# A change to a kernel

A Trainium2 kernel in Tile for eight cores. Each change is traced through the code before it is run; then its result is given, and at the end why.

## The inputs

From the reference program:

~~~python
kernel_name = 'mk_seq_preln_d2_jaxref_r8_8dbafa'
~~~

The reference program's inputs, by name, type and shape, before any split over the cores:

~~~text
L0_attn_hidden_states: bfloat16 [16, 512, 128]
L0_attn_w_attn: bfloat16 [384, 128]
L0_attn_b_attn: bfloat16 [384]
L0_attn_w_proj: bfloat16 [128, 128]
L0_attn_b_proj: bfloat16 [128]
L0_ffn_Wg: bfloat16 [128, 8]
L0_ffn_bg: bfloat16 [8]
L0_ffn_W1: bfloat16 [8, 128, 512]
L0_ffn_b1: bfloat16 [8, 512]
L0_ffn_W2: bfloat16 [8, 512, 128]
L0_ffn_b2: bfloat16 [8, 128]
L1_attn_w_Q: bfloat16 [128, 128]
L1_attn_w_K: bfloat16 [128, 128]
L1_attn_w_V: bfloat16 [128, 128]
L1_ffn_w_gate: bfloat16 [352, 128]
L1_ffn_w_up: bfloat16 [352, 128]
L1_ffn_w_down: bfloat16 [128, 352]
~~~

## The kernel

This version passes the check below.

~~~python
import ml_dtypes
import numpy as np
import concourse.bass as bass
from concourse import mybir
BF = mybir.dt.bfloat16
F32 = mybir.dt.float32
FR = mybir.dt.float32r
H16 = mybir.dt.float16
I32 = mybir.dt.int32
ALU = mybir.AluOpType
ACT = mybir.ActivationFunctionType
AX = mybir.AxisListType
NSEQ = 2
T = 512
E = 128
H = 16
NE = 8
FF = 512
IW = 352
EPS = 1e-5
SC = float(8 ** -0.5)
TIE = 1.0 - 2.0 ** -22
MAGIC = 1.5 * 2.0 ** 22
L1SHIFT = 3.0
LIM0 = 8.0 * 76.0 ** 2
LIM1 = 8.0 * 14.0 ** 2
LIM1_MEAN = 8.0 * 3.2 ** 2
WARM0, WARM1, WARM2, WARM3 = 5, 6, 1, 2
def input_shard_spec():
    return {"L0_attn_hidden_states": (("core_a", "core_b", "hbm"), None, None)}
def kernel(tc, ins, outs):
    nc = tc.nc
    out = outs[0]
    V, S, G, PE, SP = nc.vector, nc.scalar, nc.gpsimd, nc.tensor, nc.sync
    ident_np = np.eye(128, dtype=np.float32)
    hm_np = np.zeros((128, 12), np.float32)
    for p in range(128):
        hm_np[p, (p // 8) % 8] = 1.0
        hm_np[p, 8 + (p // 8) % 4] = 1.0
    const_np = np.concatenate([ident_np, hm_np, np.full((128, 4), -0.5, np.float32), np.full((128, 1), -L1SHIFT, np.float32)], axis=1)
    sel_np = np.zeros((128, 3, 128), np.float32)
    for p in range(128):
        for k in range(3):
            sel_np[p, k, 32 * k + p // 8] = 1.0
    const_d = nc.inline_tensor(const_np)
    sel_d = nc.inline_tensor(sel_np.reshape(128, 384).astype(ml_dtypes.bfloat16))
    zero_d = nc.inline_tensor(np.zeros((1, NE * FF // 2), np.float32))
    from contextlib import ExitStack
    with ExitStack() as st:
        cp = st.enter_context(tc.sbuf_pool(name="const", bufs=1))
        wk = st.enter_context(tc.sbuf_pool(name="work", bufs=2))
        pt_pool = st.enter_context(tc.sbuf_pool(name="pt", bufs=4))
        ps_sc = st.enter_context(tc.psum_pool(name="ps_sc", bufs=2))
        ps_o = st.enter_context(tc.psum_pool(name="ps_o", bufs=2))
        ps_m = st.enter_context(tc.psum_pool(name="ps_m", bufs=2))
        st.enter_context(tc.manual_schedule(engines={mybir.EngineType.PE, mybir.EngineType.Activation, mybir.EngineType.Pool}))
        def ct(shape, dt, name):
            return cp.tile(shape, dt, name=name)
        va0 = ct([128, 4, 2, 1088], FR, "va0")
        for kb in range(4):
            eng = (V, G, G, G)[kb]
            eng.memset(va0[:, kb].bitcast(F32), 0.0)
            vk = va0[:, kb].rearrange("p g (h x) -> p g h x", x=136)
            eng.memset(vk[:, 0, :, 64:72].bitcast(F32), 1.0)
            eng.memset(vk[:, 1, :, 0:8].bitcast(F32), 1.0)
        xin = ct([128, NSEQ, 4, E], BF, "xin")
        xd = ins["L0_attn_hidden_states"]
        SP.dma_start(out=xin[:, 0], in_=xd[0].rearrange("(n p) e -> p n e", p=128))
        cst = ct([128, 145], F32, "cst")
        S.dma_start(out=cst[:], in_=const_d[:])
        wa = ct([128, 3, E], BF, "wa")
        S.dma_start(out=wa[:], in_=ins["L0_attn_w_attn"].rearrange("(c p) e -> p c e", p=128))
        wp = ct([128, E], BF, "wp")
        for b in range(2):
            SP.dma_start(out=wp[:, 64 * b:64 * b + 64].rearrange("p (a c) -> p a c", a=2),
                         in_=ins["L0_attn_w_proj"].rearrange("p (a b c) -> p b a c", a=2, b=2)[:, b])
        ba = ct([128, 3], BF, "ba")
        SP.dma_start(out=ba[:], in_=ins["L0_attn_b_attn"].rearrange("(c p) -> p c", p=128))
        bvp = ct([128, 1], BF, "bvp")
        for a in range(2):
            for b in range(2):
                o = 256 + 64 * a + 32 * b
                SP.dma_start(out=bvp[64 * b + 32 * a:64 * b + 32 * a + 32, :],
                             in_=ins["L0_attn_b_attn"][o:o + 32].rearrange("(p o) -> p o", o=1))
        bpb = ct([128, E], BF, "bpb")
        SP.dma_start(out=bpb[:], in_=ins["L0_attn_b_proj"].rearrange("(o e) -> o e", o=1).broadcast_to([128, E]))
        SP.dma_start(out=xin[:, 1], in_=xd[1].rearrange("(n p) e -> p n e", p=128))
        wg = ct([128, NE], BF, "wg")
        SP.dma_start(out=wg[0:127], in_=ins["L0_ffn_Wg"][0:127, :])
        SP.dma_start(out=wg[127:128], in_=ins["L0_ffn_bg"].rearrange("(o x) -> o x", o=1))
        wgr = ct([128, NE], BF, "wgr")
        G.memset(wgr[96:128], 0.0)
        SP.dma_start(out=wgr[0:127], in_=ins["L0_ffn_Wg"][127:128, :].broadcast_to([127, NE]))
        wraw = ct([128, 2 * NE * FF], BF, "wraw")
        w1, w1r = (wraw[:, NE * FF * i:NE * FF * (i + 1)].rearrange("p (x f) -> p x f", x=NE) for i in range(2))
        SP.dma_start(out=w1[0:127], in_=ins["L0_ffn_W1"][:, 0:127, :].rearrange("x d f -> d x f"))
        SP.dma_start(out=w1[127:128], in_=ins["L0_ffn_b1"].rearrange("(o x) f -> o x f", o=1))
        SP.dma_start(out=w1r[127:128].rearrange("p x f -> p (x f)").bitcast(F32), in_=zero_d[:])
        SP.dma_start(out=w1r[0:127], in_=ins["L0_ffn_W1"][:, 127:128, :].rearrange("x d f -> d x f").broadcast_to([127, NE, FF]))
        w2 = ct([128, NE, 4, E], BF, "w2")
        for e in range(NE):
            SP.dma_start(out=w2[:, e], in_=ins["L0_ffn_W2"][e].rearrange("(c p) d -> p c d", p=128))
        b2p = ct([128, E], BF, "b2p")
        G.memset(b2p[:], 0.0)
        SP.dma_start(out=b2p[0:NE, :], in_=ins["L0_ffn_b2"][:, :])
        wqkv1 = ct([128, 3, E], BF, "wqkv1")
        for i, n in enumerate(("w_Q", "w_K", "w_V")):
            SP.dma_start(out=wqkv1[:, i], in_=ins["L1_attn_" + n][:, :])
        wf = ct([128, 1120], BF, "wf")
        G.memset(wf[96:128, IW + 256:IW + 384], 0.0)
        G.memset(wf[96:128, IW + 640:IW + 768], 0.0)
        SP.dma_start(out=wf[:, 0:IW], in_=ins["L1_ffn_w_down"][:, :])
        for k, n in enumerate(("w_gate", "w_up")):
            o = IW + 384 * k
            wd = ins["L1_ffn_" + n]
            SP.dma_start(out=wf[:, o:o + 256].rearrange("p (c e) -> p c e", c=2),
                         in_=wd[0:256, :].rearrange("(c p) e -> p c e", p=128))
            SP.dma_start(out=wf[0:96, o + 256:o + 384], in_=wd[256:352, :])
        idb = ct([128, 128], BF, "idb")
        V.tensor_copy(idb[:], cst[:, 0:128])
        idf = cst[:, 0:128]
        idh = ct([128, 128], H16, "idh")
        V.tensor_copy(idh[:], cst[:, 0:128])
        hm0, hm1 = cst[:, 128:136], cst[:, 136:140]
        mhalf = cst[:, 140:144]
        shift1 = cst[:, 144:145]
        baf = ct([128, 3], F32, "baf")
        V.tensor_copy(baf[:], ba[:])
        selb = ct([128, 3, 128], BF, "selb")
        S.dma_start(out=selb[:].rearrange("p a b -> p (a b)"), in_=sel_d[:])
        oneb = ct([16, 128], BF, "oneb")
        G.memset(oneb[:], 1.0)
        bad = ct([128, 2 * NSEQ], F32, "bad")
        kp0 = ct([16, 8], F32, "kp0")
        G.memset(kp0[:], 0.0)
        junk = ct([128, 512], BF, "junk")
        V.memset(junk[:], 0.0)
        pj = ps_sc.tile([128, 2, 512], F32, name="pj", tag="sc")
        def warm(n, w=512):
            for _ in range(n):
                PE.matmul(pj[:, 0, 0:w], junk[:, 0:128], junk[:, 0:w], start=True, stop=True)
        bkm = ct([128, 8], F32, "bkm")
        V.tensor_scalar(bkm[:], hm0, baf[:, 1:2], None, op0=ALU.mult)
        warm(WARM0)
        pw = ps_m.tile([128, 4, 128], BF, name="pw", tag="m")
        for c in range(3):
            PE.transpose(pw[:, c], wa[:, c], idb[:])
        PE.transpose(pw[:, 3], wp[:], idb[:])
        wT = ct([128, 4, 128], FR, "wT")
        S.activation(wT[:], pw[:], ACT.Copy)
        x_f = ct([128, NSEQ, 4, E], F32, "x_f")
        rst = ct([128, NSEQ, 4, H], F32, "rst")
        vv0 = va0[:].rearrange("p k g (h x) -> p k g h x", x=136)
        def ln_stats(src, nt):
            stt = wk.tile([128, nt, 6], F32, name="stt", tag="stt")
            mv = wk.tile([128, nt, 2], F32, name="mv", tag="mv")
            rs = wk.tile([128, nt], F32, name="rs", tag="rs")
            for t in range(nt):
                V.bn_stats(stt[:, t], src[:, t])
                V.bn_aggr(mv[:, t], stt[:, t])
            G.tensor_scalar(rs[:], mv[:, :, 1], EPS, None, op0=ALU.add)
            G.tensor_tensor(rs[:], rs[:], mhalf[:, 0:nt], op=ALU.pow)
            return mv, rs
        def norm_T(s, src, dt, res, const_col=False, head=False):
            mv, rs = ln_stats(src, 4)
            yield 2
            w = 127 if const_col else E
            xn = wk.tile([128, 4, E], F32 if dt == FR else dt, name="xn", tag="xn")
            if const_col:
                G.memset(xn[:, :, 127:128], 1.0)
            for t in range(4):
                V.tensor_scalar(xn[:, t, 0:w], src[:, t, 0:w], mv[:, t, 0:1], rs[:, t:t + 1],
                                op0=ALU.subtract, op1=ALU.mult)
                if t == 1:
                    yield 3
            if head:
                warm(WARM1)
            pT = ps_m.tile([128, T], F32 if dt == FR else dt, name="pT", tag="m")
            for t in range(4):
                PE.transpose(pT[:, t * 128:(t + 1) * 128], xn[:, t], idf if dt == FR else idh[:])
            xT = wk.tile([128, T], dt, name="xT", tag="xT")
            yield
            if head:
                S.activation(xT[:], pT[:], ACT.Copy)
                warm(WARM2)
            else:
                V.tensor_copy(xT[:], pT[:])
            yield 2
            res["xT"] = xT
        def qkv(s, wq, wkk, wv, dt, res, bq=None, bk=None, act_q=False):
            xT = res["xT"]
            pq = ps_m.tile([128, T], F32, name="pq", tag="m")
            PE.matmul(pq[:], wq, xT[:], start=True, stop=True)
            qT = wk.tile([128, T], dt, name="qT", tag="qT")
            pk = ps_m.tile([128, T], F32, name="pk", tag="m")
            PE.matmul(pk[:], wkk, xT[:], start=True, stop=True)
            yield
            nm = 8 if dt == FR else 4
            km = wk.tile([128, nm, T], dt, name="km", tag="km")
            kT = wk.tile([128, T], dt, name="kT", tag="kT", bufs=1)
            q2 = wk.tile([128, T], BF, name="q2", tag="q2", bufs=1)
            k2 = wk.tile([128, T], BF, name="k2", tag="k2", bufs=1)
            if act_q:
                S.activation(k2[:], pk[:], ACT.Square, bias=bk)
                S.activation(q2[:], pq[:], ACT.Square, bias=bq)
                S.activation(qT[:], pq[:], ACT.Identity, bias=bq)
                V.tensor_scalar(kT[:], pk[:], bk, None, op0=ALU.add)
            elif bq is None:
                V.tensor_copy(kT[:], pk[:])
                V.tensor_copy(qT[:], pq[:])
            else:
                V.tensor_scalar(kT[:], pk[:], bk, None, op0=ALU.add)
                V.tensor_scalar(qT[:], pq[:], bq, None, op0=ALU.add)
            mask = hm0 if dt == FR else hm1
            if not res.get("slow"):
                mk = wk.tile([128, nm], F32, name="mk", tag="mk")
                yield from check(s, 0 if dt == FR else 1, qT, kT, q2, k2, act_q, mk[:], mask)
                mask = mk[:]
            if dt == H16:
                pv = ps_m.tile([128, 4, H, 8], F32, name="pv", tag="m")
                for t in range(4):
                    PE.matmul(pv[:, t], xT[:, t * 128:(t + 1) * 128], wv, start=True, stop=True)
            for v in range(nm):
                V.tensor_scalar(km[:, v], kT[:], mask[:, v:v + 1], None, op0=ALU.mult)
                if v % 2:
                    yield
            if dt == FR:
                res["qkv"] = (qT, km, va0)
            else:
                va = wk.tile([128, 4, H, 9], H16, name="va1", tag="va1")
                G.memset(va[:, :, :, 8:9], 1.0)
                V.tensor_copy(va[:, :, :, 0:8], pv[:])
                yield
                res["qkv"] = (qT, km, va)
        def check(s, layer, qT, kT, q2, k2, squared, mk, mask):
            if not squared:
                for d, a in ((k2, kT), (q2, qT)):
                    for o in (0, 256):
                        G.tensor_tensor(d[:, o:o + 256], a[:, o:o + 256], a[:, o:o + 256], op=ALU.mult)
                        yield 2
            if layer:
                kb = wk.tile([128, 2], F32, name="kb", tag="kb")
                kb2 = wk.tile([128, 1], BF, name="kb2", tag="kb2")
                V.tensor_reduce(kb[:, 0:1], kT[:], axis=AX.X, op=ALU.add)
                V.tensor_scalar(kb[:, 1:2], kb[:, 0:1], (LIM1 / LIM1_MEAN) ** 0.5 / T, None, op0=ALU.mult)
                V.tensor_tensor(kb2[:], kb[:, 1:2], kb[:, 1:2], op=ALU.mult)
            yield 2
            pn = ps_m.tile([128, 4, 128], F32, name="pn", tag="m")
            pf = pn[:].rearrange("p a b -> p (a b)")
            PE.matmul(pf, selb[:, 1], k2[:], start=True, stop=False)
            if layer:
                PE.matmul(pf, selb[:, 2], kb2[:, 0:1].broadcast_to([128, T]), start=False, stop=False)
            PE.matmul(pf, selb[:, 0], q2[:], start=False, stop=True)
            yield
            rm = wk.tile([128, 4], F32, name="rm", tag="rm")
            V.tensor_reduce(rm[:], pn[:], axis=AX.X, op=ALU.max)
            fl = wk.tile([16, 4], BF, name="fl", tag="fl")
            pr = wk.tile([16, 4], F32, name="pr", tag="pr")
            kc = wk.tile([16, 8], F32, name="kc", tag="kc")
            if layer == 0:
                V.tensor_copy(kp0[:, 3:7], rm[32:48])
                V.tensor_tensor(kc[:, 1:7], kp0[:, 1:7], kp0[:, 0:6], op=ALU.max)
                V.tensor_tensor(kc[:, 0:4], kc[:, 3:7], kc[:, 1:5], op=ALU.max)
                V.tensor_tensor(pr[:], rm[0:16], kc[:, 0:4], op=ALU.mult)
                V.tensor_scalar(fl[:], pr[:], LIM0, None, op0=ALU.is_gt)
            else:
                V.tensor_reduce(kc[:, 0:1], rm[0:16], axis=AX.X, op=ALU.max)
                V.tensor_reduce(kc[:, 1:2], rm[32:48], axis=AX.X, op=ALU.max)
                V.tensor_copy(kc[:, 2:3], rm[64:80, 0:1])
                V.tensor_scalar(pr[:, 0:2], kc[:, 1:3], kc[:, 0:1], None, op0=ALU.mult)
                V.tensor_scalar(fl[:, 0:2], pr[:, 0:2], LIM1, None, op0=ALU.is_gt)
            yield 3
            n = 2 if layer else 4
            pc = ps_m.tile([128, 1], F32, name="pc", tag="m")
            for i in range(n):
                PE.matmul(pc[:], oneb[:], fl[:, i:i + 1], start=i == 0, stop=i == n - 1)
            yield
            V.scalar_tensor_tensor(mk, pc[:, 0:1].broadcast_to(list(mask.shape)), 0.5, mask, op0=ALU.is_lt, op1=ALU.mult)
            V.tensor_scalar(bad[:, 2 * layer + s:2 * layer + s + 1], pc[:], 0.5, None, op0=ALU.is_gt)
        def true_max(s, layer, res):
            qT, km, va = res["qkv"]
            ms = wk.tile([128, 4, H], F32, name="ms", tag="ms", bufs=1)
            n = 16 // km.shape[1]
            for qb in range(4):
                w = 128 * (qb + 1) if layer == 0 else T
                for h in range(H):
                    r = slice(128 // n * (h // (16 // n)), 128 // n * (h // (16 // n)) + 128 // n)
                    sc = ps_sc.tile([128, 512], F32, name="scm", tag="sc")
                    PE.matmul(sc[:, 0:w], qT[r, qb * 128:(qb + 1) * 128], km[r, h % (16 // n), 0:w], start=True, stop=True)
                    cp_ = wk.tile([128, T], F32, name="cpm", tag="fxn", bufs=1)
                    V.tensor_copy(cp_[:, 0:w], sc[:, 0:w])
                    if layer == 0:
                        G.affine_select(out=cp_[:, w - 128:w], in_=cp_[:, w - 128:w], pattern=[[-1, 128]],
                                        compare_op=ALU.is_ge, fill=-3e38, base=0, channel_multiplier=1)
                    V.tensor_reduce(ms[:, qb, h:h + 1], cp_[:, 0:w], axis=AX.X, op=ALU.max)
            pm = ps_m.tile([16, T], F32, name="pmx", tag="m")
            for qb in range(4):
                PE.transpose(pm[:, qb * 128:(qb + 1) * 128], ms[:, qb], idf)
            mT = wk.tile([128, T], BF, name="mT", tag="q2", bufs=1)
            V.memset(mT[:], 0.0)
            V.tensor_scalar(mT[0:16], pm[:], -1.0, None, op0=ALU.mult)
            res["mT"] = mT
        def v0(res, g):
            pv = ps_m.tile([128, 4, 8, 8], F32, name="pv0", tag="m")
            for t in range(4):
                PE.matmul(pv[:, t], res["xT"][:, t * 128:(t + 1) * 128],
                          wT[:, 2].rearrange("p (a b c) -> p a b c", a=2, b=2)[:, :, g], start=True, stop=True)
            yield
            V.tensor_copy(vv0[:, :, g, :, 64 * g:64 * g + 8], pv[:])
            res["v%d" % g] = True
            yield
        def score(dst, res, h, kb, lo, hi):
            qT, km, va = res["qkv"]
            mT = res.get("mT")
            n = 16 // km.shape[1]
            r = slice(128 // n * (h // (16 // n)), 128 // n * (h // (16 // n)) + 128 // n)
            PE.matmul(dst, km[r, h % (16 // n), kb * 128:(kb + 1) * 128], qT[r, lo:hi],
                      start=True, stop=mT is None)
            if mT is not None:
                PE.matmul(dst, idb[:, h:h + 1].broadcast_to([128, 128]), mT[:, lo:hi], start=False, stop=True)
        def units0(res, done):
            us = []
            for hf in range(2):
                box = {}
                for v in range(8):
                    for part in ((0, 1) if hf else (1,)):
                        us.append(unit0(res, box, hf, v, part, done if (v % 4, part) == (3, 1) else None))
            return us
        def unit0(res, box, hf, v, part, done):
            q0, c, g, hs = hf * 256, {}, v // 4, (v, 8 + v)
            def sco():
                c["sc"] = sc = ps_sc.tile([128, 2, 512], F32, name="sc", tag="sc")
                if part == 0:
                    for kb in range(2):
                        for j in range(2):
                            score(sc[:, j, kb * 256:kb * 256 + 256], res, hs[j], kb, 256, 512)
                else:
                    for j in range(2):
                        score(sc[:, j, 0:256], res, hs[j], 2 * hf, q0, q0 + 256)
                    for j in range(2):
                        score(sc[:, j, 256:384], res, hs[j], 2 * hf + 1, q0 + 128, q0 + 256)
            def act():
                c["pt"] = pt = pt_pool.tile([128, 2, 512], FR, name="pt0", tag="pt")
                n = 384 if part else 512
                S.activation(pt[:, :, 0:n], c["sc"][:, :, 0:n], ACT.Exp, scale=SC)
                if part:
                    dg = pt[:].rearrange("p j (a b) -> p j a b", b=256)[:, :, :, 0:128]
                    G.affine_select(out=dg, in_=dg, pattern=[[0, 2], [0, 2], [1, 128]],
                                    compare_op=ALU.is_ge, fill=0.0, base=0, channel_multiplier=-1)
            def post():
                va = res["qkv"][2]
                assert res["v%d" % g]
                if "po" not in box:
                    box["po"] = ps_o.tile([128, 2, 256], F32, name="po0", tag="o")
                po, pt = box["po"], c["pt"]
                for j in range(2):
                    h8 = 4 * j + v % 4
                    st_ = lambda kb: va[:, kb, g, h8 * 128:h8 * 128 + 128]
                    first, last = v % 4 == 0 and j == 0, v % 4 == 3 and j == 1
                    if part == 0:
                        for kb in range(2):
                            PE.matmul(po[:, g], st_(kb), pt[:, j, kb * 256:kb * 256 + 256],
                                      start=first and kb == 0, stop=False)
                    else:
                        PE.matmul(po[:, g], st_(2 * hf), pt[:, j, 0:256], start=first and hf == 0, stop=False)
                        PE.matmul(po[:, g, 128:256], st_(2 * hf + 1), pt[:, j, 256:384], start=False, stop=last)
                if done:
                    done(hf, g, box["po"])
            return sco, act, post
        def units1(res, spans, done):
            us = []
            for t0, nt in spans:
                box = {}
                for i, (g, v) in enumerate((g, v) for g in range(2) for v in range(4)):
                    hs = (8 * g + v, 8 * g + 4 + v)
                    for k2 in range(nt):
                        kbs = range(4) if nt == 1 else range(2 * k2, 2 * k2 + 2)
                        ends = (i == 0 and k2 == 0, i == 7 and k2 == nt - 1)
                        us.append(unit1(res, box, t0, nt, hs, kbs, ends, done))
            return us
        def unit1(res, box, t0, nt, hs, kbs, ends, done):
            c, n = {}, 128 * nt
            def sco():
                c["sc"] = sc = ps_sc.tile([128, 2, len(kbs), n], F32, name="sc1", tag="sc")
                for k, kb in enumerate(kbs):
                    for j in range(2):
                        score(sc[:, j, k], res, hs[j], kb, t0 * 128, t0 * 128 + n)
            def act():
                c["pt"] = pt = pt_pool.tile([128, 2, len(kbs), n], H16, name="pt1", tag="pt")
                S.activation(pt[:], c["sc"][:], ACT.Exp, scale=SC, bias=-L1SHIFT)
            def post():
                va = res["qkv"][2]
                if "po" not in box:
                    box["po"] = ps_o.tile([128, nt, H, 9], F32, name="po1", tag="o")
                po, pt = box["po"], c["pt"]
                work = [(j, k, q) for j in range(2) for k in range(len(kbs)) for q in range(nt)]
                for j, k, q in work:
                    PE.matmul(po[:, q, hs[j]], pt[:, j, k, q * 128:(q + 1) * 128], va[:, kbs[k], hs[j]],
                              start=ends[0] and (j, k, q) == work[0], stop=ends[1] and (j, k, q) == work[-1])
                if ends[1]:
                    done(t0, nt, box["po"])
            return sco, act, post
        def units_moe(s, res, done):
            us = []
            for e in range(NE):
                box = {}
                for c2 in range(2):
                    us.append(unit_moe(s, res, box, e, c2, done if (e, c2) == (NE - 1, 1) else None))
            return us
        def unit_moe(s, res, box, e, c2, done):
            c = {}
            def sco():
                c["sc"] = sc = ps_sc.tile([128, 2, T], F32, name="sch", tag="sc")
                for k in range(2):
                    ch = c2 * 2 + k
                    PE.matmul(sc[:, k], w1s[:, e, ch * 128:(ch + 1) * 128], res["xT"][:], start=True, stop=True)
            def act():
                c["h"] = h = wk.tile([128, 2, T], H16, name="hT", tag="hT", bufs=4)
                S.activation(h[:], c["sc"][:], ACT.Gelu)
            def post():
                if "py" not in box:
                    box["py"] = ps_o.tile([128, 4, E], F32, name="py", tag="o")
                py = box["py"]
                for t in range(4):
                    for k in range(2):
                        PE.matmul(py[:, t], c["h"][:, k, t * 128:(t + 1) * 128], w2[:, e, 2 * c2 + k],
                                  start=(c2, t, k) == (0, 0, 0), stop=(c2, t, k) == (1, 3, 1))
                if c2 == 1:
                    for t in range(4):
                        V.scalar_tensor_tensor(x_f[:, s, t], py[:, t], res["wt"][:, t, e:e + 1], x_f[:, s, t],
                                               op0=ALU.mult, op1=ALU.add)
                if done:
                    done()
            return sco, act, post
        bias_bc = ct([128, E], F32, "bias_bc")
        bvb = ct([128, 128], FR, "bvb")
        def bias_prep():
            V.tensor_copy(bvb[:], bvp[:, 0:1].broadcast_to([128, 128]))
            yield
            pb = ps_m.tile([128, E], F32, name="pb", tag="m")
            PE.matmul(pb[:], bvb[:], wT[:, 3], start=True, stop=True)
            yield
            V.tensor_tensor(bias_bc[:], pb[:], bpb[:], op=ALU.add)
            yield
        def pre0(s, res, act_q=False):
            yield from norm_T(s, xin[:, s], FR, res, head=act_q)
            yield from qkv(s, wT[:, 0], wT[:, 1], wT[:, 2], FR, res, baf[:, 0:1], baf[:, 1:2], act_q)
        def post0(s, hf, po):
            for t in range(2 * hf, 2 * hf + 2):
                G.tensor_tensor(x_f[:, s, t], xin[:, s, t], bias_bc[:], op=ALU.add)
            sm = wk.tile([128, 256], F32, name="sm", tag="sm")
            rr = wk.tile([128, 256], F32, name="rr", tag="rr")
            aT = wk.tile([128, 256], FR, name="aT", tag="aT")
            half = [(g, slice(64 * g, 64 * g + 64), slice(64 - 64 * g, 128 - 64 * g)) for g in range(2)]
            for g, o, z in half:
                V.tensor_copy(sm[o], po[z, g])
            yield
            V.reciprocal(rr[:], sm[:])
            yield 2
            for g, o, z in half:
                V.tensor_tensor(aT[o], po[o, g], rr[o], op=ALU.mult)
            yield 3
            pp = ps_m.tile([128, 2, E], F32, name="pp", tag="m")
            for t in range(2):
                PE.matmul(pp[:, t], aT[:, t * 128:(t + 1) * 128], wT[:, 3], start=True, stop=True)
            yield
            V.tensor_tensor(x_f[:, s, 2 * hf:2 * hf + 2], x_f[:, s, 2 * hf:2 * hf + 2], pp[:], op=ALU.add)
            yield
        w1s = ct([128, NE, FF], FR, "w1s")
        wgs = ct([128, NE], FR, "wgs")
        def moe_prep():
            V.tensor_tensor(wgs[:], wg[:], wgr[:], op=ALU.subtract)
            for e in range(NE):
                for o in (0, 256):
                    G.tensor_tensor(w1s[:, e, o:o + 256], w1[:, e, o:o + 256], w1r[:, e, o:o + 256], op=ALU.subtract)
                    yield 2
        wpad = ct([128, NSEQ, 4, 128], H16, "wpad")
        def late_init():
            G.memset(wpad[:], 0.0)
            yield
        def moe_pre(s, res):
            yield from norm_T(s, x_f[:, s], FR, res, const_col=True)
            zT = res["xT"]
            pg = ps_m.tile([128, 4, NE], F32, name="pg", tag="m")
            for t in range(4):
                PE.matmul(pg[:, t], zT[:, t * 128:(t + 1) * 128], wgs[:], start=True, stop=True)
            yield
            lg = wk.tile([128, 4, NE], F32, name="lg", tag="lg")
            V.tensor_copy(lg[:], pg[:])
            mx = wk.tile([128, 4, 8], F32, name="mx", tag="mx")
            for t in range(4):
                V.max(mx[:, t], lg[:, t])
            dl = wk.tile([128, 4], F32, name="dl", tag="dl")
            V.tensor_tensor(dl[:], mx[:, :, 0], mx[:, :, 1], op=ALU.subtract)
            yield 2
            th = wk.tile([128, 4], F32, name="th", tag="th")
            S.activation(th[:], dl[:], ACT.Tanh, scale=0.5)
            yield 2
            w2v = wk.tile([128, 4], F32, name="w2v", tag="w2v")
            V.tensor_scalar(w2v[:], th[:], -0.5, 0.5, op0=ALU.mult, op1=ALU.add)
            m1 = wk.tile([128, 4, NE], F32, name="m1", tag="m1")
            m2 = wk.tile([128, 4, NE], F32, name="m2", tag="m2")
            bc = lambda a: a.broadcast_to([128, 4, NE])
            V.tensor_tensor(m1[:], lg[:], bc(mx[:, :, 0:1]), op=ALU.is_ge)
            V.tensor_tensor(m2[:], lg[:], bc(mx[:, :, 1:2]), op=ALU.is_ge)
            V.tensor_tensor(m1[:], m1[:], bc(th[:].rearrange("p (t o) -> p t o", o=1)), op=ALU.mult)
            V.tensor_tensor(m2[:], m2[:], bc(w2v[:].rearrange("p (t o) -> p t o", o=1)), op=ALU.mult)
            wt = wk.tile([128, 4, NE], F32, name="wt", tag="wt")
            V.tensor_tensor(wt[:], m1[:], m2[:], op=ALU.add)
            V.tensor_copy(wpad[:, s, :, 0:NE], wt[:])
            res["wt"] = wt
            yield 3
            pwt = ps_m.tile([128, 4, 128], H16, name="pwt", tag="m")
            for t in range(4):
                PE.transpose(pwt[:, t], wpad[:, s, t], idh[:])
            yield
            wtT = wk.tile([128, 4, 128], H16, name="wtT", tag="wtT")
            V.tensor_copy(wtT[:], pwt[:])
            yield 2
            pb2 = ps_m.tile([128, 4, E], F32, name="pb2", tag="m")
            for t in range(4):
                PE.matmul(pb2[:, t], wtT[:, t], b2p[:], start=True, stop=True)
            yield
            V.tensor_tensor(x_f[:, s], x_f[:, s], pb2[:], op=ALU.add)
            yield
        def fp4(dst, src, nb, pool, tg):
            n = nb * 16
            v3 = lambda a: a.rearrange("p (b k) -> p b k", k=16)
            am = pool.tile([128, nb], F32, name=tg + "am", tag="fam", bufs=1)
            sc_ = pool.tile([128, nb], F32, name=tg + "sc", tag="fsc", bufs=1)
            ri = pool.tile([128, nb], F32, name=tg + "ri", tag="fri", bufs=1)
            xn = pool.tile([128, n], F32, name=tg + "xn", tag="fxn", bufs=1)
            pw_ = pool.tile([128, n], F32, name=tg + "pw", tag="fpw", bufs=1)
            b3 = lambda a: a[:].rearrange("p (b o) -> p b o", o=1).broadcast_to([128, nb, 16])
            V.tensor_reduce(am[:], v3(src), axis=AX.X, op=ALU.max, apply_absolute_value=True)
            yield
            V.tensor_scalar(sc_[:], am[:], 1.0 / 6.0, 1e-12, op0=ALU.mult, op1=ALU.max)
            V.reciprocal(ri[:], sc_[:])
            V.tensor_scalar(ri[:], ri[:], TIE, None, op0=ALU.mult)
            yield
            V.tensor_tensor(v3(xn[:]), v3(src), b3(ri), op=ALU.mult)
            yield
            V.tensor_scalar(pw_[:].bitcast(I32), xn[:].bitcast(I32), 0x7F800000, None, op0=ALU.bitwise_and)
            yield
            V.tensor_scalar(pw_[:], pw_[:], 1.0, MAGIC, op0=ALU.max, op1=ALU.mult)
            yield
            V.tensor_tensor(xn[:], xn[:], pw_[:], op=ALU.add)
            yield
            V.tensor_tensor(xn[:], xn[:], pw_[:], op=ALU.subtract)
            yield
            V.tensor_tensor(v3(dst), v3(xn[:]), b3(sc_), op=ALU.mult)
            yield
        wgu = ct([128, 2, IW], H16, "wgu")
        wdT = ct([128, 3, E], H16, "wdT")
        def ffn_prep():
            wq = ct([128, 1120], H16, "wq")
            for k in range(2):
                yield from fp4(wq[:, 560 * k:560 * k + 560], wf[:, 560 * k:560 * k + 560], 35, wk, "wf")
            yield
            for k in range(2):
                p1 = ps_m.tile([128, 384], H16, name="p1", tag="m")
                for c in range(3):
                    PE.transpose(p1[:, c * 128:(c + 1) * 128], wq[:, IW + 384 * k + c * 128:IW + 384 * k + (c + 1) * 128], idh[:])
                yield
                V.tensor_copy(wgu[:, k], p1[:, 0:IW])
                yield
            p2 = ps_m.tile([128, 3, 128], H16, name="p2", tag="m")
            for c in range(3):
                n = 128 if c < 2 else 96
                PE.transpose(p2[0:n, c], wq[:, c * 128:c * 128 + n], idh[:])
            yield
            V.tensor_copy(wdT[:, 0:2], p2[:, 0:2])
            V.tensor_copy(wdT[0:96, 2], p2[0:96, 2])
            yield
        mine = ct([128, NSEQ, 4, E], BF, "mine")
        def send(s, t0, nt):
            last = (s, t0 + nt) == (1, 4)
            o = (4 * s + t0) * 8 * E
            every = wraw[:, o:o + nt * 8 * E].rearrange("p (r f) -> p r f", r=8)
            with tc.collective(replica_groups=[list(range(8))], shared_outs=[every], sems=1) as cc:
                (recv,) = cc.sems
                cc.remote_dma_broadcast_einops(every, mine[:, s, t0:t0 + nt].rearrange("p t e -> p (t e)"),
                                               remote_sem=recv, repeat="R p f -> S p R f")
                cc.wait_inc(recv, 16, acquire=[every])
            dst = out.rearrange("(r s) (t p) e -> s t p r e", s=2, p=128)[s]
            for t in range(nt):
                for h in range(2):
                    (S if last and h else SP).dma_start(out=dst[t0 + t, :, 4 * h:4 * h + 4],
                                                        in_=every[:, 4 * h:4 * h + 4, t * E:(t + 1) * E])
        flag_m = ct([128, 8], BF, "flag_m")
        flag_e = ct([128, 8, 8], BF, "flag_e")
        flag_f = ct([128, 2], F32, "flag_f")
        flag_i = ct([128, 1], I32, "flag_i")
        def share_flag():
            V.tensor_reduce(flag_f[:, 0:1], bad[:], axis=AX.X, op=ALU.max)
            V.tensor_copy(flag_m[:], flag_f[:, 0:1].broadcast_to([128, 8]))
            yield
            with tc.collective(replica_groups=[list(range(8))], shared_outs=[flag_e[:]], sems=1) as cc:
                (recv,) = cc.sems
                cc.remote_dma_broadcast_einops(flag_e[:], flag_m[:], remote_sem=recv, repeat="R p f -> S p R f")
                cc.wait_inc(recv, 16, acquire=[flag_e[:]])
            yield 8
            V.tensor_reduce(flag_f[:, 1:2], flag_e[:].rearrange("p a b -> p (a b)"), axis=AX.X, op=ALU.max)
            V.tensor_copy(flag_i[:], flag_f[:, 1:2])
            yield
        def pre1(s, res):
            yield from norm_T(s, x_f[:, s], H16, res)
            yield from qkv(s, wqkv1[:, 0], wqkv1[:, 1], wqkv1[:, 2], H16, res)
            if s == NSEQ - 1:
                yield from share_flag()
        def post1(s, t0, nt, po):
            r = rst[:, s, t0:t0 + nt]
            V.reciprocal(r, po[:, :, :, 8])
            an = wk.tile([128, nt, E], F32, name="an1", tag="an1")
            V.tensor_tensor(an[:].rearrange("p q (h d) -> p q h d", h=H), po[:, :, :, 0:8],
                            r.rearrange("p q (h o) -> p q h o", o=1).broadcast_to([128, nt, H, 8]), op=ALU.mult)
            yield
            xh = x_f[:, s, t0:t0 + nt]
            V.tensor_tensor(xh, xh, an[:], op=ALU.add)
            yield
            yield from ffn(s, t0, nt)
        def ffn(s, t0, nt):
            mv, rs = ln_stats(x_f[:, s, t0:t0 + nt], nt)
            yield 2
            xn = wk.tile([128, nt, E], F32, name="xn3", tag="xn3", bufs=1)
            for t in range(nt):
                V.tensor_scalar(xn[:, t], x_f[:, s, t0 + t], mv[:, t, 0:1], rs[:, t:t + 1],
                                op0=ALU.subtract, op1=ALU.mult)
            yield
            xq = wk.tile([128, nt, E], H16, name="xq", tag="xq")
            yield from fp4(xq[:].rearrange("p t e -> p (t e)"), xn[:].rearrange("p t e -> p (t e)"), nt * 8, wk, "fx")
            yield 2
            px = ps_o.tile([128, nt, 128], H16, name="px", tag="o")
            for t in range(nt):
                PE.transpose(px[:, t], xq[:, t], idh[:])
            yield
            xqT = wk.tile([128, nt, 128], H16, name="xqT", tag="xqT")
            V.tensor_copy(xqT[:], px[:])
            yield
            fillh.append(ffn_h(s, t0, nt, xqT))
        def ffn_h(s, t0, nt, xqT):
            yield
            hh = wk.tile([128, nt, IW], F32, name="hh", tag="hh", bufs=1)
            for t in range(nt):
                pg = ps_m.tile([128, IW], F32, name="pgt", tag="m")
                PE.matmul(pg[:], xqT[:, t], wgu[:, 0], start=True, stop=True)
                pu = ps_m.tile([128, IW], F32, name="pup", tag="m")
                PE.matmul(pu[:], xqT[:, t], wgu[:, 1], start=True, stop=True)
                yield 1
                th = wk.tile([128, IW], F32, name="tht", tag="tht", bufs=1)
                S.activation(th[:], pg[:], ACT.Tanh, scale=0.5)
                yield
                V.scalar_tensor_tensor(th[:], th[:], 1.0, pg[:], op0=ALU.add, op1=ALU.mult)
                yield
                V.scalar_tensor_tensor(hh[:, t], th[:], 0.5, pu[:], op0=ALU.mult, op1=ALU.mult)
                yield 2
            hq = wk.tile([128, nt, IW], H16, name="hq", tag="hq")
            yield from fp4(hq[:].rearrange("p t e -> p (t e)"), hh[:].rearrange("p t e -> p (t e)"), nt * 22, wk, "fh")
            yield 2
            ph = ps_m.tile([128, nt, 3, 128], H16, name="ph", tag="m")
            for t in range(nt):
                for c in range(3):
                    n = 128 if c < 2 else 96
                    PE.transpose(ph[0:n, t, c], hq[:, t, c * 128:c * 128 + n], idh[:])
            yield 2
            hqT = wk.tile([128, nt, 3, 128], H16, name="hqT", tag="hqT")
            V.tensor_copy(hqT[:, :, 0:2], ph[:, :, 0:2])
            V.tensor_copy(hqT[0:96, :, 2], ph[0:96, :, 2])
            yield 2
            pd = ps_m.tile([128, nt, E], F32, name="pd", tag="m")
            for t in range(nt):
                for c in range(3):
                    n = 128 if c < 2 else 96
                    PE.matmul(pd[:, t], hqT[0:n, t, c], wdT[0:n, c], start=(c == 0), stop=(c == 2))
            yield
            V.tensor_tensor(mine[:, s, t0:t0 + nt], x_f[:, s, t0:t0 + nt], pd[:], op=ALU.add)
            yield
            send(s, t0, nt)
            yield
        from collections import deque
        R0, RM, R1 = ([{} for s in range(NSEQ)] for _ in range(3))
        crit, fill, fillh = deque(), deque(), deque()
        clock = [0]
        def step(q, n=1):
            while q and n:
                g = q[0]
                if wake.get(id(g), 0) > clock[0]:
                    break
                try:
                    w = next(g)
                    wake[id(g)] = clock[0] + (w or 0)
                    n -= 1
                except StopIteration:
                    wake.pop(id(g), None)
                    q.popleft()
        def drain(q):
            while q:
                clock[0] += 100
                step(q, 1)
        wake = {}
        def after0(s):
            def done(hf, g, po):
                if hf == 1 and s == 0:
                    crit.append(v0(R0[1], g)) if g == 0 else crit.appendleft(v0(R0[1], g))
                if g == 1:
                    crit.append(post0(s, hf, po))
                    if hf == 1:
                        crit.append(moe_pre(s, RM[s]))
            return done
        def after1(s):
            return lambda t0, nt, po: fill.append(post1(s, t0, nt, po))
        stages = [
            (units0(R0[0], after0(0)), [pre0(1, R0[1])], [late_init(), moe_prep()]),
            (units0(R0[1], after0(1)), [], []),
            (units_moe(0, RM[0], lambda: crit.append(pre1(0, R1[0]))), [], [ffn_prep()]),
            (units_moe(1, RM[1], lambda: crit.append(pre1(1, R1[1]))), [], []),
            (units1(R1[0], ((0, 2), (2, 2)), after1(0)), [], []),
            (units1(R1[1], ((0, 2), (2, 1), (3, 1)), after1(1)), [], []),
        ]
        for _ in pre0(0, R0[0], act_q=True):
            pass
        warm(WARM3)
        LAG = 2
        pend = deque()
        first = True
        for k, (us, cr, fi) in enumerate(stages):
            if first:
                us[0][0]()
                first = False
            crit.extend(cr)
            fill.extend(fi)
            for i, u in enumerate(us):
                if i + 1 < len(us):
                    us[i + 1][0]()
                elif k + 1 < len(stages):
                    drain(crit)
                    stages[k + 1][0][0][0]()
                clock[0] += 1
                u[1]()
                if k == 0 and i < 2:
                    for _ in v0(R0[0], i):
                        pass
                    if i == 1:
                        for _ in bias_prep():
                            pass
                pend.append(u[2])
                if len(pend) > LAG:
                    pend.popleft()()
                step(crit, 2)
                step(fillh, 4)
                if k > 1 or i >= 8:
                    step(fill, 6 if k >= 4 else 1)
        while pend:
            pend.popleft()()
        while crit or fill or fillh:
            clock[0] += 1
            step(crit)
            step(fillh, 3)
            step(fill, 4)
        def run(gen):
            for _ in gen:
                pass
        def run_units(us):
            for u in us:
                for f in u:
                    f()
        unsafe = nc.values_load(flag_i[0:1, 0:1], min_val=0, max_val=1)
        with tc.If(unsafe > 0):
            for s in range(NSEQ):
                r0, rm_, r1 = {"slow": True}, {}, {"slow": True}
                run(pre0(s, r0))
                run(v0(r0, 0))
                run(v0(r0, 1))
                true_max(s, 0, r0)
                run_units(units0(r0, lambda hf, g, po: run(post0(s, hf, po)) if g else None))
                run(moe_pre(s, rm_))
                run_units(units_moe(s, rm_, None))
                run(norm_T(s, x_f[:, s], H16, r1))
                run(qkv(s, wqkv1[:, 0], wqkv1[:, 1], wqkv1[:, 2], H16, r1))
                true_max(s, 1, r1)
                def finish(t0, nt, po):
                    run(post1(s, t0, nt, po))
                    while fillh:
                        run(fillh.popleft())
                run_units(units1(r1, ((0, 2), (2, 2)), finish))
~~~

## The check

Each version is built for the chip and then run in the instruction-level simulator with its race detector on. The run must end, and the outputs must be finite and agree with the reference within bounds. A version can fail by a data race, a semaphore race, a deadlock, NaN or inf, wrong values, a read of memory that it has not written, or a refusal by the build. The simulator fills memory that was never written with NaN and refuses most reads of bytes that still belong to an earlier tile. Tile gives a tile its slot at its first write; tiles of one tag take their slots in the order in which the code first writes them, while other ready work may be reordered; a deadlock over slots is found when the kernel is built.

## Change 1, to the kernel above

~~~diff
--- before.py
+++ after.py
@@ -19,7 +19,7 @@
 IW = 352
 EPS = 1e-5
 SC = float(8 ** -0.5)
-TIE = 1.0 - 2.0 ** -22
+TIE = 1.0 + 2.0 ** -22
 MAGIC = 1.5 * 2.0 ** 22
 L1SHIFT = 3.0
 LIM0 = 8.0 * 76.0 ** 2
@@ -523,7 +523,7 @@
             yield
             V.tensor_tensor(x_f[:, s], x_f[:, s], pb2[:], op=ALU.add)
             yield
-        def fp4(dst, src, nb, pool, tg):
+        def fp4(dst, src, nb, pool, tg, M=V):
             n = nb * 16
             v3 = lambda a: a.rearrange("p (b k) -> p b k", k=16)
             am = pool.tile([128, nb], F32, name=tg + "am", tag="fam", bufs=1)
@@ -534,12 +534,12 @@
             b3 = lambda a: a[:].rearrange("p (b o) -> p b o", o=1).broadcast_to([128, nb, 16])
             V.tensor_reduce(am[:], v3(src), axis=AX.X, op=ALU.max, apply_absolute_value=True)
             yield
+            V.tensor_scalar(ri[:], am[:], TIE / 6.0, 1e-12, op0=ALU.mult, op1=ALU.max)
             V.tensor_scalar(sc_[:], am[:], 1.0 / 6.0, 1e-12, op0=ALU.mult, op1=ALU.max)
-            V.reciprocal(ri[:], sc_[:])
-            V.tensor_scalar(ri[:], ri[:], TIE, None, op0=ALU.mult)
-            yield
-            V.tensor_tensor(v3(xn[:]), v3(src), b3(ri), op=ALU.mult)
-            yield
+            V.reciprocal(ri[:], ri[:])
+            yield
+            M.tensor_tensor(v3(xn[:]), v3(src), b3(ri), op=ALU.mult)
+            yield 1 if M is V else 2
             V.tensor_scalar(pw_[:].bitcast(I32), xn[:].bitcast(I32), 0x7F800000, None, op0=ALU.bitwise_and)
             yield
             V.tensor_scalar(pw_[:], pw_[:], 1.0, MAGIC, op0=ALU.max, op1=ALU.mult)
@@ -548,8 +548,8 @@
             yield
             V.tensor_tensor(xn[:], xn[:], pw_[:], op=ALU.subtract)
             yield
-            V.tensor_tensor(v3(dst), v3(xn[:]), b3(sc_), op=ALU.mult)
-            yield
+            M.tensor_tensor(v3(dst), v3(xn[:]), b3(sc_), op=ALU.mult)
+            yield 1 if M is V else 2
         wgu = ct([128, 2, IW], H16, "wgu")
         wdT = ct([128, 3, E], H16, "wdT")
         def ffn_prep():
@@ -616,20 +616,21 @@
                             r.rearrange("p q (h o) -> p q h o", o=1).broadcast_to([128, nt, H, 8]), op=ALU.mult)
             yield
             xh = x_f[:, s, t0:t0 + nt]
-            V.tensor_tensor(xh, xh, an[:], op=ALU.add)
-            yield
-            yield from ffn(s, t0, nt)
-        def ffn(s, t0, nt):
+            M = V if (s, t0 + nt) == (1, 4) else G
+            M.tensor_tensor(xh, xh, an[:], op=ALU.add)
+            yield
+            yield from ffn(s, t0, nt, M)
+        def ffn(s, t0, nt, M):
             mv, rs = ln_stats(x_f[:, s, t0:t0 + nt], nt)
             yield 2
             xn = wk.tile([128, nt, E], F32, name="xn3", tag="xn3", bufs=1)
             for t in range(nt):
-                V.tensor_scalar(xn[:, t], x_f[:, s, t0 + t], mv[:, t, 0:1], rs[:, t:t + 1],
+                M.tensor_scalar(xn[:, t], x_f[:, s, t0 + t], mv[:, t, 0:1], rs[:, t:t + 1],
                                 op0=ALU.subtract, op1=ALU.mult)
             yield
             xq = wk.tile([128, nt, E], H16, name="xq", tag="xq")
-            yield from fp4(xq[:].rearrange("p t e -> p (t e)"), xn[:].rearrange("p t e -> p (t e)"), nt * 8, wk, "fx")
-            yield 2
+            yield from fp4(xq[:].rearrange("p t e -> p (t e)"), xn[:].rearrange("p t e -> p (t e)"), nt * 8, wk, "fx", M)
+            yield 3
             px = ps_o.tile([128, nt, 128], H16, name="px", tag="o")
             for t in range(nt):
                 PE.transpose(px[:, t], xq[:, t], idh[:])
@@ -637,8 +638,8 @@
             xqT = wk.tile([128, nt, 128], H16, name="xqT", tag="xqT")
             V.tensor_copy(xqT[:], px[:])
             yield
-            fillh.append(ffn_h(s, t0, nt, xqT))
-        def ffn_h(s, t0, nt, xqT):
+            fillh.append(ffn_h(s, t0, nt, xqT, M))
+        def ffn_h(s, t0, nt, xqT, M):
             yield
             hh = wk.tile([128, nt, IW], F32, name="hh", tag="hh", bufs=1)
             for t in range(nt):
@@ -655,8 +656,8 @@
                 V.scalar_tensor_tensor(hh[:, t], th[:], 0.5, pu[:], op0=ALU.mult, op1=ALU.mult)
                 yield 2
             hq = wk.tile([128, nt, IW], H16, name="hq", tag="hq")
-            yield from fp4(hq[:].rearrange("p t e -> p (t e)"), hh[:].rearrange("p t e -> p (t e)"), nt * 22, wk, "fh")
-            yield 2
+            yield from fp4(hq[:].rearrange("p t e -> p (t e)"), hh[:].rearrange("p t e -> p (t e)"), nt * 22, wk, "fh", M)
+            yield 3
             ph = ps_m.tile([128, nt, 3, 128], H16, name="ph", tag="m")
             for t in range(nt):
                 for c in range(3):
~~~

### Trace

1. Hunks in order.
 - `TIE` becomes `1.0 + 2.0 ** -22`.
 - `fp4` gains `M=V`.
 - `ri` (tag `fri`) is written from `am` with `TIE / 6.0`, then inverted in place. The multiply by TIE and the old order of `sc_` and `ri` go.
 - The multiply into `xn` (tag `fxn`, bufs=1) and the last multiply into `dst` move to `M`. Their yields become 1 or 2.
 - `post1` picks `M = V if (s, t0 + nt) == (1, 4) else G`, used for the residual add.
 - `ffn` and `ffn_h` take `M`; the normalising `tensor_scalar` into `xn3` moves to `M`; `yield 2` becomes `yield 3` after both `fp4` calls.
 - No semaphore and no shape changes.

2. TIE. Does the quantiser still push ties downward? In fp32, 1/6 is 11184810.67 units of 2^-26, and TIE/6 is 11184813.33, rounded to 11184813. That is 1.75·2^-23 relative above 1/6. The multiply by `am`, taken as one rounding, and the reciprocal, if rounded within half an ulp, cost at most 2^-24 each. So `ri` lies at least 0.75·2^-23 below the exact inverse. At the tie 5.0 this is about 0.94 ulp, which the product rounds below 5. The largest element still gives 5.99999, which goes to 6. When `am` is 0, `ri` is 1/1e-12, finite, and `xn` is 0. Values hold.

3. Operand legality for Pool. `xh`, `an`, `xn3`, `x_f`, `mv`, `rs`, `src`, `ri`, `sc_`, `xn` and `dst` (`xq` or `hq`) all come from SBUF pools. PSUM readers in this stretch such as `V.tensor_tensor(an..., po...)` and the `scalar_tensor_tensor` pair stay on V. The Trainium skill's PSUM page bars GpSimd from PSUM; no moved line has such an operand. Pointer scalars `mv[:, t, 0:1]` and `rs[:, t:t + 1]` are both F32. Clean.

4. Names. `ffn(s, t0, nt, M)` and `ffn_h(s, t0, nt, xqT, M)` each have one caller, and both callers pass `M`. `ffn_prep` calls `fp4` without M, so it uses V. `ri` is written from `am` after the reduce and before its reciprocal. No unwritten read.

5. Order on Pool. `tc.manual_schedule(engines={PE, Activation, Pool})` leaves V to the scheduler but holds Pool to the order in which the code emits. The five `fp4` tags `fam`, `fsc`, `fri`, `fxn`, `fpw` have bufs=1 and are shared by `"fx"` calls (queue `fill`) and `"fh"` calls (queue `fillh`). Can an `"fx"` write to `xn` be emitted on Pool while an `"fh"` tile still awaits its last Pool reader? The emission has to be run by hand.

6. When blocks arrive. Stage k=4 has spans (0,2),(2,2), 16 units each; with LAG 2 the post of unit 15 runs at i=17. That appends block A, `post1(0,0,2)`, with M=G. Unit 31's post runs at k=5, i=1, appending block B, `post1(0,2,2)`, M=G since (0,4) is not (1,4). The distance is 16 iterations. Call A's clock 0; B's is 16. `drain(crit)` at the end of stage 4 may add hundreds to the clock, so this needs a check at A's waits (step 8). `ffn_prep` needs 23 fill steps across the 32 iterations of k=2 and 3, so `fill` is empty when A comes.

7. Block A in `fill`, 6 steps per clock.
 - Clock 0: reciprocal and `an`; Pool add; `ln_stats`, `yield 2`.
 - Clock 2: Pool `xn3`; reduce; `ri`/`sc_`; Pool multiply into `xn`, yield 2.
 - Clock 4: and, max, add, subtract; Pool last multiply, yield 2.
 - Clock 6: `yield 3`.
 - Clock 9: transposes, `xqT` copy, `fillh.append(ffn_h(...))`. `step(fillh, 4)` stands before `step(fill, ...)`, so A's second half begins at 10.

8. Block A in `fillh`, 4 steps per clock.
 - Clock 10: bare yield; t=0 matmuls, `yield 1`.
 - Clock 11: Tanh, two `scalar_tensor_tensor`, `yield 2`.
 - Clock 13: t=1 matmuls, `yield 1`.
 - Clock 14: Tanh and the pair, `yield 2`. This is k=4, i=31, where the drain may jump the clock. A's wake of 14 is met either way, and the next wake is set after the jump, so the spacing holds.
 - Clock 16: `"fh"` reduce; `ri`/`sc_`; Pool multiply into A's `xn`, yield 2.
 - Clock 18: and, max, add, subtract. All four steps are spent, so the last multiply is not emitted here.
 - Clock 19: `M.tensor_tensor(v3(dst), v3(xn[:]), b3(sc_), op=ALU.mult)` on Pool.

9. Block B in `fill`.
 - Clock 16: `an`, Pool add, `ln_stats`, `yield 2`.
 - Clock 18, after A's four steps: Pool `xn3`; reduce; `ri` and `sc_`; then `M.tensor_tensor(v3(xn[:]), v3(src), b3(ri), op=ALU.mult)` on Pool, the first write of B's `"fx"` `xn`.
 So Pool's order is: B's write into `xn` (clock 18), then A's last multiply (clock 19).

10. What B's write needs. Tag `fxn` has one slot, held by A's `xn`. Its release depends on every accessor of A's tile, the last being A's Pool multiply at clock 19. That multiply stands behind B's write on Pool, whose order is fixed. B waits for A's release, and A waits behind B: a cycle. Could V's freedom open it? V can run A's four elementwise operations first, but it cannot move A's multiply past B's on Pool. The passing code had both multiplies on V, which may delay B's write until A's reader is done. Nothing printed closes this one.

11. Remaining places. In the If block `run` finishes each block in turn, so no interleaving occurs there. The one-slot tags `xn3` and `hh` are used by one queue each, in sequence. Cross-core reads on Pool (step 3) raise no concern, since every moved operation is partition-wise.

12. Weighing. Values and operands hold. The fault is a slot cycle on `fxn` between the `"fh"` call of block (0,0,2) and the `"fx"` call of block (0,2,2). It follows from the emission order and does not depend on run timing, so it should be met while the kernel is built, before any data moves. The forecast is a deadlock over slots.

Verdict before the run: it deadlocks (chance of passing: 5 in 100).

### Result

The version deadlocked.

~~~text
concourse.bass_interp.DeadlockException: Deadlock detected!
Tile fxsc_2496 (needed by I-2502, InstTensorScalarPtr from kernel.py::538) is waiting for a slot of tag 'fsc' of pool 'work' (bufs=1); all of that tag's slots are held by fhsc_2434.
Tile fxxn_2498 (needed by I-2504, InstTensorTensor from kernel.py::541) is waiting for a slot of tag 'fxn' of pool 'work' (bufs=1); all of that tag's slots are held by fhxn_2436.
If the tiles on a line above must be live at the same time, raise bufs= for their tag or give some of them another tag.
Core 0, ins I-2520, InstTensorTensor from kernel.py::551 deadlocked waiting for instruction I-2504, InstTensorTensor from kernel.py::541 to start in instruction I-2520
Core 0, ins I-2536, InstTensorScalarPtr from kernel.py::543 deadlocked waiting for instruction I-2504, InstTensorTensor from kernel.py::541 to complete in instruction I-2536
Core 0, ins I-2537, InstTensorScalarPtr from kernel.py::545 deadlocked waiting for instruction I-2536, InstTensorScalarPtr from kernel.py::543 to complete in instruction I-2537
Core 0, ins I-2538, InstTensorTensor from kernel.py::547 deadlocked waiting for instruction I-2537, InstTensorScalarPtr from kernel.py::545 to complete in instruction I-2538
Core 0, ins I-2538, InstTensorTensor from kernel.py::547 deadlocked waiting for instruction I-2504, InstTensorTensor from kernel.py::541 to complete in instruction I-2538
Core 0, ins I-2538, InstTensorTensor from kernel.py::547 deadlocked waiting for instruction I-2536, InstTensorScalarPtr from kernel.py::543 to complete in instruction I-2538
Core 0, ins I-2539, InstTensorTensor from kernel.py::549 deadlocked waiting for instruction I-2537, InstTensorScalarPtr from kernel.py::545 to complete in instruction I-2539
Core 0, ins I-2539, InstTensorTensor from kernel.py::549 deadlocked waiting for instruction I-2504, InstTensorTensor from kernel.py::541 to complete in instruction I-2539
[cut]
~~~

## Trying a fix

Steps 9 and 10 found this: `fxxn_2498` is block B's tile, I-2504 (line 541) its Pool multiply, I-2520 (line 551) block A's last multiply, which holds `fhxn_2436`. The same reader holds `fhsc_2434`, so `fsc` needs the cure too, and `fri` has the same slip.

~~~diff
--- before.py
+++ after.py
@@ -528,7 +528,7 @@
             v3 = lambda a: a.rearrange("p (b k) -> p b k", k=16)
             am = pool.tile([128, nb], F32, name=tg + "am", tag="fam", bufs=1)
-            sc_ = pool.tile([128, nb], F32, name=tg + "sc", tag="fsc", bufs=1)
-            ri = pool.tile([128, nb], F32, name=tg + "ri", tag="fri", bufs=1)
-            xn = pool.tile([128, n], F32, name=tg + "xn", tag="fxn", bufs=1)
+            sc_ = pool.tile([128, nb], F32, name=tg + "sc", tag="xsc" if tg == "fx" else "fsc", bufs=1)
+            ri = pool.tile([128, nb], F32, name=tg + "ri", tag="xri" if tg == "fx" else "fri", bufs=1)
+            xn = src if tg == "fx" else pool.tile([128, n], F32, name=tg + "xn", tag="fxn", bufs=1)
             pw_ = pool.tile([128, n], F32, name=tg + "pw", tag="fpw", bufs=1)
             b3 = lambda a: a[:].rearrange("p (b o) -> p b o", o=1).broadcast_to([128, nb, 16])
~~~

The `"fx"` call works in place on its F32 temporary `xn3`, so it needs no `fxn` slot; `xsc` and `xri` belong to the `fill` queue alone. `fam` and `fpw` stay shared, but only V touches them. Two tags of 64 bytes per partition are added. The risk is a later wait hidden so far: block (1,0,2)'s `px` may find both slots of tag `o` held until V reads the next `po1`, which V is free to do. Chance of passing: 83 in 100.

The patched version passed the check.

The run confirms that the patch cures the fault for the check, with Pool's work kept; it was not run on a chip and tests no hunk alone. "so `fsc` needs the cure too" is false: I-2504 reads `ri`, not `sc_`. "`fri` has the same slip" is false: in the `"fx"` and `"fh"` calls each `ri` write and its multiply are emitted within one clock. In place, `xn3` stays held until the last `"fx"` multiply.

## Why change 1 failed

The rule that decides is in the code and in the slot rule under "The check". `tc.manual_schedule` lists Pool, so Pool keeps its emitted order, and a tag with `bufs=1` gives its slot to a new tile only after the last reader of the old one. A first write emitted on Pool before that reader, also on Pool, can never start. The `fsc` wait is a consequence, not a second cycle.

The passing kernel had both multiplies on V, which is not listed, and with its shorter yields the `"fh"` reader was emitted before block B's write.

On a chip. The build stops while the instructions are being ordered, so no program exists and nothing reaches a chip.

The trace in hindsight. Steps 9 and 10 decided the case, and their clocks hold when recounted. The message does not print which block each tile belongs to, so the pair (0,0,2) and (0,2,2) is likely, from the recount. The `fsc` wait was not named in the trace. The patched version keeps the `TIE` change, which settles step 2's doubt for the checked inputs.

To carry over. When an operation moves to an engine listed in `manual_schedule`, and its tiles share a one-slot tag between two interleaved emission queues, write out that engine's emitted order. Check that neither a first write of a new tile, nor an operation that needs such a write made on another engine, precedes there the last use of the old one.
